# A change to a kernel

A Trainium2 kernel in raw Bass. Each change is traced through the code before it is run; then its result is given, and at the end why.

## The inputs

From the reference program:

~~~python
kernel_name = 'mk_vit_tower_d1_tok_img768_r4_924ded'
~~~

The reference program's inputs, by name, type and shape:

~~~text
x: float32 [8, 3, 128, 128]
L0_tok_gamma: float32 [3840]
L0_tok_beta: float32 [3840]
L0_tok_W: float32 [3840, 192]
L0_tok_b: float32 [192]
L0_attn_W_in: float32 [902, 192]
L0_attn_conv_w: float32 [512, 1, 4]
L0_attn_conv_b: float32 [512]
L0_attn_dt_bias: float32 [6]
L0_attn_A_log: float32 [6]
L0_attn_D_param: float32 [6]
L0_attn_norm_w: float32 [384]
L0_attn_W_out: float32 [192, 384]
L0_ffn_Ws: float32 [192, 9]
L0_ffn_bs: float32 [9]
L0_ffn_W1: float32 [9, 192, 768]
L0_ffn_b1: float32 [9, 768]
L0_ffn_W2: float32 [9, 768, 192]
L0_ffn_b2: float32 [9, 192]
~~~

## The kernel

This version passes the check below. Parts that the changes do not touch are left out, as marked.

~~~python
import concourse.bass as bass
from concourse import mybir
from contextlib import ExitStack
FP32 = mybir.dt.float32
I32 = mybir.dt.int32
U32 = mybir.dt.uint32
ALU = mybir.AluOpType
ACT = mybir.ActivationFunctionType
AX = mybir.AxisListType
P = 128
TOKENS, D = 512, 192
TILES = TOKENS // P
IMGS, SEQ = 8, 64
HALF = (slice(0, TOKENS // 2), slice(TOKENS // 2, TOKENS))
PATCH, CH = 16, 3
SHIFTS = 5
FEATS = PATCH * PATCH * CH * SHIFTS
EXT = PATCH + 2
KT = 8
QUADS = 4
QW = P // QUADS
DH = D // 2
DI, DS, NH, HD = 384, 64, 6, 64
NC4 = (DI + 2 * DS) // P
TAPS = 4
XB = (1, 2, 1, 2)
ZB = (5, 6, 7)
SB = (4, 0, 4, 0)
YB = ((3, 4), (1, 2))
OB = (0, 6, 3, 4)
SUMS = (5, 7)
TURN = (5, 7)
UB = (1, 2, 0, 6, 3, 4)
DB = (5, 2)
DC = DI // P
PAIR = (slice(0, 2), slice(2, 4))
NE, FF = 9, 768
NR = NE - 1
FC = FF // P
FG = FC // 2
KB = D - P
OVER = (TOKENS - 1) // P
SLOTS = NR + OVER
STEPS = TILES + NR
WARM = (3, 2, 2, 1)
LAST = 96
RANKS = 2 * P
COUNTS = RANKS + TILES * NR
TOKS = COUNTS + TILES * NR
EPS = 1e-5
C_ID, C_STRICT, C_CUM = 0, P, 2 * P
C_IOTA = C_CUM + SEQ
C_BEFORE = C_IOTA + 16
C_LANE = C_BEFORE + P
C_TOK = C_LANE + P
C_N = C_TOK + TILES + 1
V_GAMMA, V_BETA = 0, SHIFTS * KT
V_TOKB = 2 * SHIFTS * KT
V_CW = V_TOKB + D
V_CB = V_CW + NC4 * TAPS
V_DTB = V_CB + NC4
V_ALOG = V_DTB + NH
V_DPAR = V_ALOG + NH
V_NW = V_DPAR + NH
V_BS = V_NW + DI // P
V_MULT = V_BS + NE
V_N = V_MULT + KT
def vit_tower(nc, xT_d, wtok_d, const_d, vec_d, win_d, wout_d, ws_d, b2_d, w1a_d, w1b_d, w2_d, rows_d, base_d, out_d):
    ctx = ExitStack()
    with ctx:
        def sb(name, shape, dt=FP32):
            return ctx.enter_context(nc.sbuf_tensor(name, shape, dt))
        def sem(name):
            return ctx.enter_context(nc.semaphore(name))
# ... lines 75 to 96 left out
        def view(*dims):
            n = 1
            for d in dims:
                n *= d
            a = arena[:, place[0]:place[0] + n]
            place[0] += n
            if len(dims) == 2:
                a = a.rearrange("p (a b) -> p a b", b=dims[1])
            if len(dims) == 3:
                a = a.rearrange("p (a b c) -> p a b c", b=dims[1], c=dims[2])
            return a
# ... lines 108 to 114 left out
        Ct = view(TOKENS)
        zsT = view(DC, TOKENS)
        sq = view(DC, TOKENS)
        segr = view(TILES, DI)
        E = view(TILES, DI)
        xdt = view(TILES, DI)
        GTm = view(TILES, SEQ)
        M = view(TILES, NH * SEQ).rearrange("p t (h l) -> p t h l", l=SEQ)
# ... lines 123 to 146 left out
        ea = sb("ea", [P, NH])
        dcol = sb("dcol", [P, DC])
        skip = sb("skip", [P, DC, P])
        lg = sb("lg", [P, TILES, NE])
        ex = sb("ex", [P, TILES, NE])
# ... lines 152 to 158 left out
        earlier = sb("earlier", [P, TILES + 1, NR])
# ... lines 160 to 180 left out
        ps = ctx.enter_context(nc.psum_tensor("ps", [P, 8, 512], FP32))
        ident = cst[:, C_ID:C_ID + P]
        strict = cst[:, C_STRICT:C_STRICT + P]
        cum = cst[:, C_CUM:C_CUM + SEQ]
        iota = cst[:, C_IOTA:C_IOTA + NE]
        before = cst[:, C_BEFORE:C_BEFORE + P]
# ... lines 187 to 193 left out
        router_loaded = sem("router_loaded")
        expert_loaded = [sem(f"expert_loaded{i}") for i in range(NE)]
        overflow_loaded = sem("overflow_loaded")
        ones_set = sem("ones_set")
        eps_set = sem("eps_set")
        minus_half_set = sem("minus_half_set")
        mean_set = sem("mean_set")
        b1_loaded = sem("b1_loaded")
        b1_turned = sem("b1_turned")
        b1_ready = sem("b1_ready")
        b1_picked = sem("b1_picked")
        wout_scaled = sem("wout_scaled")
        seen_ready = sem("seen_ready")
        first_shift_ready = sem("first_shift_ready")
        wc_ready = sem("wc_ready")
        squares_ready = sem("squares_ready")
        square_rows_ready = sem("square_rows_ready")
        square_rows_copied = sem("square_rows_copied")
        sums_blanked = sem("sums_blanked")
        gamma_rows_ready = sem("gamma_rows_ready")
        gamma_rows_copied = sem("gamma_rows_copied")
        gamma_sums_ready = sem("gamma_sums_ready")
        beta_rows_ready = sem("beta_rows_ready")
        beta_rows_copied = sem("beta_rows_copied")
        beta_sums_ready = sem("beta_sums_ready")
        quad_rows_ready = sem("quad_rows_ready")
        pick_ready = sem("pick_ready")
        token_squares_ready = sem("token_squares_ready")
        csc_ready = sem("csc_ready")
        projected = sem("projected")
        centred_ready = sem("centred_ready")
        h_ready = sem("h_ready")
        bn_stats_ready = sem("bn_stats_ready")
        var_ready = sem("var_ready")
        eps_added = sem("eps_added")
        rstd_ready = sem("rstd_ready")
        u_ready = sem("u_ready")
        u_turned = sem("u_turned")
        uT_ready = [sem(f"uT_ready{i}") for i in range(2)]
        xbc_ready = sem("xbc_ready")
        last_tap_ready = sem("last_tap_ready")
        conv_ready = sem("conv_ready")
        conv_silu_ready = sem("conv_silu_ready")
        dt_projected = sem("dt_projected")
        dt_copied = sem("dt_copied")
        dt_turned = sem("dt_turned")
        z_ready = sem("z_ready")
        zs_ready = sem("zs_ready")
        dt_biased = sem("dt_biased")
        softplus_ready = sem("softplus_ready")
        a_ready = sem("a_ready")
        adt_ready = sem("adt_ready")
        stairs_ready = sem("stairs_ready")
        seg_ready = sem("seg_ready")
        decay_ready = sem("decay_ready")
        cb_ready = sem("cb_ready")
        cb_masked = sem("cb_masked")
        x_turned = sem("x_turned")
        dcol_ready = sem("dcol_ready")
        skip_ready = sem("skip_ready")
        xdt_ready = sem("xdt_ready")
        M_ready = sem("M_ready")
        y_ready = sem("y_ready")
        y_gated = sem("y_gated")
        y_squared = sem("y_squared")
        squares_added = sem("squares_added")
        y_sums_ready = sem("y_sums_ready")
        out_projected = sem("out_projected")
        u2_ready = sem("u2_ready")
        u2_turned = sem("u2_turned")
        u2T_ready = [sem(f"u2T_ready{i}") for i in range(2)]
        u2T_doubled = sem("u2T_doubled")
        logits_projected = sem("logits_projected")
        logits_copied = sem("logits_copied")
        logits_ready = sem("logits_ready")
        logits_less_max = sem("logits_less_max")
        exp_ready = sem("exp_ready")
        choice_ready = sem("choice_ready")
        shares_ready = sem("shares_ready")
        shares_turned = sem("shares_turned")
        coefT_ready = sem("coefT_ready")
        ranks_ready = sem("ranks_ready")
        shares_blanked = sem("shares_blanked")
        slots_ready = sem("slots_ready")
        slot_tokens_ready = sem("slot_tokens_ready")
        indices_ready = sem("indices_ready")
        targets_ready = sem("targets_ready")
        spare_slots_ready = sem("spare_slots_ready")
        spare_tokens_ready = sem("spare_tokens_ready")
        spare_targets_ready = sem("spare_targets_ready")
        overflow_known = sem("overflow_known")
        rows_stored = sem("rows_stored")
        base_stored = sem("base_stored")
        out_stored = sem("out_stored")
        rows_gathered = [sem(f"rows_gathered{i}") for i in range(NR)]
        base_gathered = [sem(f"base_gathered{i}") for i in range(4)]
        scattered = [sem(f"scattered{i}") for i in range(4)]
        rows_turned = sem("rows_turned")
        rowsT_ready = sem("rowsT_ready")
        hidden0_ready = sem("hidden0_ready")
        gelu0_ready = sem("gelu0_ready")
        hidden_ready = sem("hidden_ready")
        gelu_ready = sem("gelu_ready")
        down_ready = sem("down_ready")
        result_ready = sem("result_ready")
        biases_ready = sem("biases_ready")
        biases_added = sem("biases_added")
        dve_done = sem("dve_done")
        act_done = sem("act_done")
        def expert(j):
            return j + 1 if j < NR else 0
        def seen_rows(t):
            return P if t < KT - 1 else LAST
        def shifts(t):
            return tuple(range(SHIFTS)) if t < KT - 1 else (0, 1, 2, 4)
        def slot_pairs(t):
            return ((0, 2), (2, 2), (4, 1)) if t < KT - 1 else ((0, 2), (2, 1), (4, 1))
        def weights_landed(t):
            return 16 if t < KT - 1 else 32
        def pixels_landed(t):
            return 16 if t < KT - 2 else 32
        def l1_bank(j, f):
            return 2 * (j % 2) + f % 2
        def l1_cols(f):
            return slice(f // 2 * P, (f // 2 + 1) * P)
        def low_rows(src):
            return src.rearrange("k (g two m) -> two k g m", two=2, m=P)
        block = ctx.enter_context(nc.Block())
        @block.sync
        def _(sp):
            for t in range(KT):
                if t < KT - 1:
                    sp.dma_start(wtok[:, t], wtok_d[t]).then_inc(wtok_loaded[t], 16)
                else:
                    sp.dma_start(wtok[0:LAST, t, 0:3], wtok_d[t, 0:LAST, 0:3]).then_inc(wtok_loaded[t], 16)
                    sp.dma_start(wtok[0:LAST, t, 4], wtok_d[t, 0:LAST, 4]).then_inc(wtok_loaded[t], 16)
                if t % 2 == 0 and t < KT - 2:
                    sp.dma_start(xT[:, t:t + 2], xT_d[:, t:t + 2]).then_inc(x_loaded[t // 2], 16)
                elif t == KT - 2:
                    sp.dma_start(xT[:, t], xT_d[:, t]).then_inc(x_loaded[t // 2], 16)
                    sp.dma_start(xT[0:LAST, t + 1], xT_d[0:LAST, t + 1]).then_inc(x_loaded[t // 2], 16)
            sp.dma_start(cst[:], const_d).then_inc(consts_loaded, 16)
            sp.dma_start(win[:], win_d).then_inc(win_loaded, 16)
            sp.dma_start(wout[:], wout_d).then_inc(wout_loaded, 16)
            sp.dma_start(ws[:], ws_d).then_inc(router_loaded, 16)
            for q in range(QUADS):
                sp.dma_start(b2[q * QW:q * QW + NE], b2_d).then_inc(router_loaded, 16)
            sp.dma_start(b1r[:], w1b_d[:, KB]).then_inc(b1_loaded, 16)
            for e in range(NE):
                sp.dma_start(w1a[:, e], w1a_d[e]).then_inc(expert_loaded[e], 16)
                for half in range(2):
                    sp.dma_start(w1b[half * KB:(half + 1) * KB, e],
                                 low_rows(w1b_d[e, 0:KB])[half]).then_inc(expert_loaded[e], 16)
                sp.dma_start(w2[:, e], w2_d[e]).then_inc(expert_loaded[e], 16)
            sp.wait_ge(u2_ready, TILES)
            sp.dma_start(rows_d.rearrange("(i p) d -> p i d", p=P), u[:]).then_inc(rows_stored, 16)
            for i in range(TILES):
                sp.wait_ge(result_ready, i + 1)
                sp.dma_start(base_d[i * P:(i + 1) * P], h[:, i, 0:D + 1]).then_inc(base_stored, 16)
            sp.wait_ge(base_stored, 16 * TILES)
            sp.dma_start(out_d.rearrange("(i p) d -> p i d", p=P), h[:, :, 0:D]).then_inc(out_stored, 16)
            sp.wait_ge(overflow_known, 1)
            spare = sp.value_load(who_i[0:1, OVER:OVER + 1], min_val=0, max_val=OVER)
            for o in range(OVER):
                with sp.If(spare < OVER - o):
                    e = sp.value_load(who_i[0:1, o:o + 1], min_val=1, max_val=NR)
                    sp.wait_ge(down_ready, STEPS + o if o else TILES)
                    sp.dma_start(w1a[:, 0], w1a_d[bass.ds(e, 1)]).then_inc(overflow_loaded, 16)
                    for half in range(2):
                        low = w1b_d[bass.ds(e, 1), 0:KB].rearrange("o k f -> (o k) f")
                        sp.dma_start(w1b[half * KB:(half + 1) * KB, 0], low_rows(low)[half]).then_inc(overflow_loaded, 16)
                    sp.dma_start(w2[:, 0], w2_d[bass.ds(e, 1)]).then_inc(overflow_loaded, 16)
            sp.wait_ge(out_stored, 16)
        @block.gpsimd
        def _(pool):
            pool.memset(ones[:], 1.0).then_inc(ones_set, 1)
            pool.memset(eps[:], EPS).then_inc(eps_set, 1)
            pool.memset(minus_half[:], -0.5).then_inc(minus_half_set, 1)
            pool.memset(coef[:], 0.0).then_inc(shares_blanked, 1)
            pool.memset(mean[:], 1.0 / QW).then_inc(mean_set, 1)
            pool.wait_ge(consts_loaded, 16)
            pool.tensor_tensor(quad_rows[:], ident[:, 0:2], ident[:, QW:QW + 2], ALU.add).then_inc(quad_rows_ready, 1)
            for q in range(2, QUADS):
                pool.wait_ge(quad_rows_ready, q - 1)
                pool.tensor_tensor(quad_rows[:], quad_rows[:], ident[:, q * QW:q * QW + 2],
                                   ALU.add).then_inc(quad_rows_ready, 1)
            pool.wait_ge(quad_rows_ready, QUADS - 1)
            for k in range(2):
                pool.tensor_scalar(pick[:, k], ones[:], quad_rows[:, k:k + 1], None, ALU.mult).then_inc(pick_ready, 1)
            pool.wait_ge(vec_loaded, 16)
            pool.wait_ge(wout_loaded, 16)
            for c in range(DI // P):
                pool.tensor_scalar(wout[:, c], wout[:, c], vec[:, V_NW + c:V_NW + c + 1], None,
                                   ALU.mult).then_inc(wout_scaled, 1)
            pool.wait_ge(wout_scaled, DI // P)
            for b in range(2):
                r = slice(b * HD, (b + 1) * HD)
                if b:
                    pool.wait_ge(dcol_ready, b)
                pool.tensor_copy(dcol[r], vec[r, V_DPAR + b:V_DPAR + NH:2]).then_inc(dcol_ready, 1)
            pool.wait_ge(dcol_ready, 2)
            for c in range(DC):
                pool.tensor_scalar(skip[:, c], ident, dcol[:, c:c + 1], None, ALU.mult).then_inc(skip_ready, 1)
            def inverse_root(tiles):
                pool.tensor_tensor(rstd[:, tiles], var[:, tiles], minus_half[:, tiles], ALU.pow).then_inc(rstd_ready, 1)
            pool.wait_ge(minus_half_set, 1)
            pool.wait_ge(var_ready, 1)
            inverse_root(slice(0, TILES))
            pool.wait_ge(eps_added, 1)
            inverse_root(slice(0, TILES))
            pool.wait_ge(adt_ready, 1)
            for i in range(TILES):
                a = adt[:, i, :].unsqueeze(2).to_broadcast([P, NH, SEQ])
                c = cum.unsqueeze(1).to_broadcast([P, NH, SEQ])
                pool.tensor_tensor(segr[:, i].rearrange("p (h l) -> p h l", l=SEQ), c, a,
                                   ALU.mult).then_inc(stairs_ready, 1)
            for half in range(2):
                pool.wait_ge(var_ready, 2 + TILES + 3 * half)
                inverse_root(PAIR[half])
                pool.wait_ge(eps_added, 2 + half)
                inverse_root(PAIR[half])
            def gather(j):
                if j >= NR:
                    pool.wait_ge(rows_turned, j - NR + 1)
                pool.indirect_dma_start(xg[:, j % NR], None, rows_d,
                                        bass.IndirectOffsetOnAxis(ap=tok_u[:, j:j + 1], axis=0)
                                        ).then_inc(rows_gathered[j % NR], 16)
            def gather_base(j):
                if j >= 4:
                    pool.wait_ge(result_ready, TILES + j - 3)
                pool.indirect_dma_start(hb[:, j % 4], None, base_d,
                                        bass.IndirectOffsetOnAxis(ap=tok_u[:, j:j + 1], axis=0)
                                        ).then_inc(base_gathered[j % 4], 16)
            def scatter(j):
                pool.wait_ge(result_ready, TILES + j + 1)
                pool.indirect_dma_start(out_d, bass.IndirectOffsetOnAxis(ap=tok_w[:, j:j + 1], axis=0),
                                        y_s[:, j % 4], None, bounds_check=TOKENS - 1, oob_is_err=False
                                        ).then_inc(scattered[j % 4], 16)
            pool.wait_ge(rows_stored, 16)
            pool.wait_ge(indices_ready, 1)
            for j in range(NR):
                gather(j)
            pool.wait_ge(base_stored, 16 * TILES)
            for j in range(4):
                gather_base(j)
            pool.wait_ge(out_stored, 16)
            pool.wait_ge(targets_ready, 1)
            for j in range(NR):
                scatter(j)
                if j + 4 < NR:
                    gather_base(j + 4)
            pool.wait_ge(spare_targets_ready, 1)
            pool.wait_ge(overflow_known, 1)
            spare = pool.value_load(who_i[0:1, OVER:OVER + 1], min_val=0, max_val=OVER)
            for o in range(OVER):
                with pool.If(spare < OVER - o):
                    j = NR + o
                    gather(j)
                    gather_base(j)
                    scatter(j)
                    pool.wait_ge(scattered[j % 4], 16 * (j // 4 + 1))
            for n in range(4):
                pool.wait_ge(scattered[n], 16 * (NR // 4))
        @block.scalar
        def _(act):
            done = [0]
            def link(ins):
                done[0] += 1
                ins.then_inc(act_done, 1)
                act.wait_ge(act_done, done[0])
            def fetch_table(f):
                act.activation(table_out[:], ones[:, 0:1], f)
            act.dma_start(vec[:], vec_d).then_inc(vec_loaded, 16)
            act.wait_ge(ones_set, 1)
            fetch_table(ACT.Exp)
            act.wait_ge(vec_loaded, 16)
            def first_shift(t):
                n = seen_rows(t)
                act.wait_ge(wtok_loaded[t], weights_landed(t))
                act.activation(wc[0:n, t, 0:D], wtok[0:n, t, 0], ACT.Copy,
                               scale=vec[0:n, V_GAMMA + t:V_GAMMA + t + 1]).then_inc(first_shift_ready, 1)
            first_shift(0)
            for t in range(KT):
                n = seen_rows(t)
                if t + 1 < KT:
                    first_shift(t + 1)
                act.wait_ge(x_loaded[t // 2], pixels_landed(t))
                act.activation(xT2[0:n, t], xT[0:n, t], ACT.Square).then_inc(squares_ready, 1)
            act.wait_ge(square_rows_ready, 1)
            act.activation(square_rows[:], ps[:, 5], ACT.Copy).then_inc(square_rows_copied, 1)
            act.wait_ge(gamma_rows_ready, 1)
            act.activation(part[:, 0:D], ps[:, 4, 0:D], ACT.Copy).then_inc(gamma_rows_copied, 1)
            act.wait_ge(gamma_sums_ready, 1)
            act.activation(csc[:, 0:D], ps[:, 4, D:2 * D], ACT.Copy).then_inc(csc_ready, 1)
            act.wait_ge(beta_rows_ready, 1)
            act.activation(beta_rows[:], ps[:, 6, 0:2 * D], ACT.Copy).then_inc(beta_rows_copied, 1)
            act.wait_ge(b1_turned, 1)
            act.activation(b1[:], ps[:, 6, 0:NE * FC].rearrange("p (f e) -> p e f", e=NE), ACT.Copy).then_inc(b1_ready, 1)
            act.activation(ea[:], vec[:, V_ALOG:V_ALOG + NH], ACT.Exp).then_inc(a_ready, 1)
            for half, bank in enumerate((0, 2)):
                act.wait_ge(u_turned, half + 1)
                act.activation(uT[0:DH, 0, HALF[half]], ps[0:DH, bank, HALF[0]], ACT.Copy).then_inc(uT_ready[half], 1)
            def last_tap(n):
                c = (n + 3) % NC4
                act.wait_ge(xbc_ready, n + 1)
                act.activation(acc[:, c], ps[:, c], ACT.Identity,
                               bias=vec[:, V_CB + c:V_CB + c + 1],
                               scale=vec[:, V_CW + c * TAPS + TAPS - 1:V_CW + c * TAPS + TAPS]
                               ).then_inc(last_tap_ready, 1)
            def silu_conv(n):
                c = (n + 3) % NC4
                act.wait_ge(conv_ready, n + 1)
                if c == 3:
                    act.activation(acc[0:DS, c], acc[0:DS, c], ACT.Silu).then_inc(conv_silu_ready, 1)
                    act.activation(Ct[0:DS, :], acc[DS:P, c], ACT.Silu).then_inc(conv_silu_ready, 1)
                else:
                    act.activation(acc[:, c], acc[:, c], ACT.Silu).then_inc(conv_silu_ready, 1)
            def silu_z(c):
                act.wait_ge(z_ready, c + 1)
                act.activation(zsT[:, c], ps[:, ZB[c]], ACT.Silu).then_inc(zs_ready, 1)
            last_tap(0)
            act.wait_ge(dt_projected, 1)
            act.activation(part[:, 0:P], ps[:, 4, 0:P], ACT.Copy).then_inc(dt_copied, 1)
            last_tap(1)
            act.wait_ge(dt_biased, 1)
            link(act.activation(dta[:], dtx[:], ACT.Abs))
            link(act.activation(dta[:], dta[:], ACT.Exp, scale=-1.0))
            act.activation(dta[:], dta[:], ACT.Ln, bias=1.0).then_inc(softplus_ready, 1)
            last_tap(2)
            last_tap(3)
            for n in range(NC4):
                silu_conv(n)
            def decay(i):
                act.wait_ge(seg_ready, i + 1)
                act.activation(E[:, i], ps[:, SB[i], 0:DI], ACT.Exp).then_inc(decay_ready, 1)
            for i in range(TILES):
                decay(i)
            for c in range(DC):
                silu_z(c)
            def square_gated(half):
                for c in range(DC):
                    act.wait_ge(y_gated, half * DC + c + 1)
                    act.activation(sq[:, c, HALF[half]], acc[:, c, HALF[half]], ACT.Square).then_inc(y_squared, 1)
            square_gated(0)
            square_gated(1)
            fetch_table(ACT.Exp)
            def keep_turned2(half):
                act.wait_ge(u2_turned, half + 1)
                act.activation(uT[:, 0, HALF[half]], ps[:, TURN[0], HALF[0]], ACT.Copy).then_inc(u2T_ready[half], 1)
            def double_turned(half):
                act.wait_ge(u2T_ready[half], 2)
                act.activation(uT[KB:P, 1, HALF[half]], uT[0:KB, 1, HALF[half]], ACT.Copy).then_inc(u2T_doubled, 1)
            keep_turned2(0)
            double_turned(0)
            keep_turned2(1)
            act.wait_ge(logits_projected, 1)
            act.activation(part[:, 0:P], ps[:, TURN[0], 0:P], ACT.Copy).then_inc(logits_copied, 1)
            double_turned(1)
            act.wait_ge(logits_less_max, 1)
            act.activation(ex[:], lg[:], ACT.Exp).then_inc(exp_ready, 1)
            fetch_table(ACT.Gelu)
            def hidden0(f):
                act.wait_ge(hidden0_ready, f // 2 + 1)
                act.activation(hT0[:, f], ps[:, UB[f]], ACT.Gelu, bias=b1[:, 0, f:f + 1]).then_inc(gelu0_ready, 1)
            def hidden(j, bias):
                act.wait_ge(hidden_ready, j + 1)
                if j >= 2:
                    act.wait_ge(down_ready, TILES + j - 1)
                for f in range(FC):
                    last = act.activation(hT[:, j % 2, f * P:(f + 1) * P], ps[:, l1_bank(j, f), l1_cols(f)], ACT.Gelu,
                                          bias=bias[:, f:f + 1])
                last.then_inc(gelu_ready, 1)
            act.wait_ge(b1_ready, 1)
            for f in range(FC):
                hidden0(f)
                if f == 1:
                    act.wait_ge(shares_turned, 1)
                    act.activation(coefT[:], ps[:, TURN[1], P:2 * P], ACT.Copy).then_inc(coefT_ready, 1)
            for j in range(NR):
                hidden(j, b1[:, j + 1])
            spare = act.value_load(who_i[0:1, OVER:OVER + 1], min_val=0, max_val=OVER)
            for o in range(OVER):
                with act.If(spare < OVER - o):
                    e = act.value_load(who_i[0:1, o:o + 1], min_val=1, max_val=NR)
                    act.wait_ge(gelu_ready, NR + o)
                    act.activation(b1_over[:], b1[:, bass.ds(e, 1)].rearrange("p o f -> p (o f)"),
                                   ACT.Copy).then_inc(b1_picked, 1)
                    act.wait_ge(b1_picked, o + 1)
                    hidden(NR + o, b1_over)
        @block.vector
        def _(dve):
            done = [0]
            def link(ins):
                done[0] += 1
                ins.then_inc(dve_done, 1)
                dve.wait_ge(dve_done, done[0])
            moments_done = [0]
            def moments(i, h_written):
                dve.wait_ge(h_ready, h_written)
                dve.bn_stats(bns[:, i], h[:, i, 0:D]).then_inc(bn_stats_ready, 1)
                moments_done[0] += 1
            vars_done = [1]
            def variances(tiles):
                for n, i in enumerate(tiles):
                    dve.wait_ge(bn_stats_ready, moments_done[0] - len(tiles) + n + 1)
                    dve.bn_aggr(bna[:, i], bns[:, i]).then_inc(var_ready, 1)
                vars_done[0] += len(tiles)
                dve.wait_ge(var_ready, vars_done[0])
                r = slice(tiles[0], tiles[-1] + 1)
                dve.tensor_scalar(var[:, r], bna[:, r, 1], EPS, None, ALU.add).then_inc(eps_added, 1)
            def normalise(tiles, roots, normed):
                dve.wait_ge(rstd_ready, roots)
                for i in tiles:
                    dve.tensor_scalar(u[:, i], h[:, i, 0:D], bna[:, i, 0:1], rstd[:, i:i + 1],
                                      ALU.subtract, ALU.mult).then_inc(normed, 1)
# ... lines 609 to 611 left out
            for t in range(KT):
                n = seen_rows(t)
                dve.wait_ge(first_shift_ready, t + 1)
                for s in shifts(t)[1:]:
# ... lines 616 to 620 left out
                    else:
                        ins.then_inc(wc_ready, 1)
            dve.wait_ge(projected, 1)
            link(dve.tensor_scalar(neg_mean[:], ps[:, 0:TILES, D], -1.0 / FEATS, None, ALU.mult))
            link(dve.tensor_tensor(square[:], neg_mean[:], neg_mean[:], ALU.mult))
            def centred(i):
                dve.scalar_tensor_tensor(h[:, i, 0:D], csc[:, 0:D], neg_mean[:, i:i + 1], ps[:, i, 0:D],
                                         ALU.mult, ALU.add).then_inc(centred_ready, 1)
            def scaled(i):
                dve.wait_ge(centred_ready, i + 1)
                dve.scalar_tensor_tensor(h[:, i, 0:D], h[:, i, 0:D], rstd[:, i:i + 1], ps[:, 5, 0:D],
                                         ALU.mult, ALU.add).then_inc(h_ready, 1)
# ... lines 633 to 655 left out
            def conv(n):
                c = (n + 3) % NC4
                dve.wait_ge(last_tap_ready, n + 1)
                for k in range(1, TAPS):
                    w = vec[:, V_CW + c * TAPS + TAPS - 1 - k:V_CW + c * TAPS + TAPS - k]
                    a3 = acc[:, c].rearrange("p (b l) -> p b l", l=SEQ)[:, :, k:]
                    p3 = ps[:, c].rearrange("p (b l) -> p b l", l=SEQ)[:, :, 0:SEQ - k]
                    ins = dve.scalar_tensor_tensor(a3, p3, w, a3, ALU.mult, ALU.add)
                    if k < TAPS - 1:
                        link(ins)
                    else:
                        ins.then_inc(conv_ready, 1)
# ... lines 668 to 687 left out
            def mix(i):
                dve.wait_ge(decay_ready, i + 1)
                g = GTm[:, i].unsqueeze(1).to_broadcast([P, NH, SEQ])
                dve.tensor_tensor(M[:, i], E[:, i].rearrange("p (h l) -> p h l", l=SEQ), g, ALU.mult).then_inc(M_ready, 1)
            def times_dt(i):
                dve.wait_ge(x_turned, i + 1)
                dve.tensor_tensor(xdt[:, i].rearrange("p (h d) -> p h d", d=HD),
                                  ps[:, XB[i], 0:DI].rearrange("p (h d) -> p h d", d=HD),
                                  dt[:, i].unsqueeze(2).to_broadcast([P, NH, HD]), ALU.mult).then_inc(xdt_ready, 1)
            def by_image(a):
                return a.rearrange("p (i b l) -> p i b l", b=2, l=SEQ)
            def gate(half):
                dve.wait_ge(y_ready, 2 * half + 2)
                dve.wait_ge(zs_ready, DC)
                for c in range(DC):
                    y = ps[:, YB[half][0]:YB[half][1] + 1, c * P:(c + 1) * P].rearrange("p b (i l) -> p i b l", l=SEQ)
                    dve.tensor_tensor(by_image(acc[:, c, HALF[half]]), y, by_image(zsT[:, c, HALF[half]]),
                                      ALU.mult).then_inc(y_gated, 1)
            def add_squares(half):
                for c in range(1, DC):
                    dve.wait_ge(y_squared, half * DC + c + 1)
                    ins = dve.tensor_tensor(sq[:, 0, HALF[half]], sq[:, 0, HALF[half]], sq[:, c, HALF[half]], ALU.add)
                    if c < DC - 1:
                        link(ins)
                    else:
                        ins.then_inc(squares_added, 1)
            def gated_variance(half):
                dve.wait_ge(y_sums_ready, half + 1)
                dve.tensor_scalar(var[:, PAIR[half]], ps[:, SUMS[half], 0:2], 1.0 / DI, EPS,
                                  ALU.mult, ALU.add).then_inc(var_ready, 1)
                vars_done[0] += 1
                dve.wait_ge(var_ready, vars_done[0])
# ... lines 720 to 728 left out
            def mixed(i):
                dve.wait_ge(out_projected, i + 1)
                dve.scalar_tensor_tensor(h[:, i, 0:D], ps[:, OB[i], 0:D], rstd[:, i:i + 1], h[:, i, 0:D],
                                         ALU.mult, ALU.add).then_inc(h_ready, 1)
            def keep_turned2(half):
                dve.wait_ge(u2_turned, half + 1)
                dve.tensor_copy(uT[0:KB, 1, HALF[half]], ps[0:KB, TURN[1], HALF[0]]).then_inc(u2T_ready[half], 1)
# ... lines 736 to 759 left out
            def wide(a):
                return a.unsqueeze(2).to_broadcast([P, TILES, NE])
# ... lines 762 to 765 left out
            def wide_r(a):
                return a.unsqueeze(2).to_broadcast([P, TILES, NR])
# ... lines 768 to 790 left out
            for i in range(TILES):
                dve.tensor_scalar(pos1[:, i], slot_lanes, rank[:, i:i + 1], None, ALU.is_equal).then_inc(slots_ready, 1)
            tok1 = ps[:, TURN[0], TOKS:TOKS + NR]
            dve.wait_ge(slot_tokens_ready, 1)
            dve.tensor_scalar(tok_u[:, 0:NR], tok1, -1.0, 0.0, ALU.add, ALU.max).then_inc(indices_ready, 1)
            def targets(n, tok, ready):
                link(dve.tensor_scalar(tok_f[:, n], tok, 0.0, cst[:, C_TOK + TILES:C_TOK + TILES + 1],
                                       ALU.is_equal, ALU.mult))
                link(dve.scalar_tensor_tensor(tok_f[:, n], tok, -1.0, tok_f[:, n], ALU.add, ALU.add))
                dve.tensor_copy(tok_w[:, n], tok_f[:, n]).then_inc(ready, 1)
            link(dve.tensor_scalar(tot[:], earlier[:, TILES], 1.0 / P, None, ALU.mult))
            targets(slice(0, NR), tok1, targets_ready)
            link(dve.tensor_tensor(gate_first[:], p4[:], oh[:, :, 0], ALU.mult))
# ... lines 804 to 819 left out
            def spare_slots():
# ... lines 821 to 824 left out
                link(dve.tensor_copy(rank_u[:], rank[:]))
                link(dve.tensor_scalar(rank_hi[:], rank_u[:].bitcast(I32), 7, None, ALU.arith_shift_right))
                link(dve.tensor_scalar(rank_lo[:], rank_u[:].bitcast(I32), P - 1, None, ALU.bitwise_and))
                link(dve.tensor_copy(f_lo[:], rank_lo[:]))
                link(dve.tensor_tensor(place4[:], place4[:], rank_hi[:], ALU.add))
# ... lines 830 to 833 left out
                for i in range(TILES):
                    dve.tensor_scalar(pos1[:, i], slot_lanes, f_lo[:, i:i + 1], None, ALU.is_equal).then_inc(spare_slots_ready, 1)
            def first_result(i):
                dve.wait_ge(down_ready, i + 1)
                dve.wait_ge(biases_added, i + 1)
                dve.scalar_tensor_tensor(h[:, i, 0:D], ps[:, DB[i % 2], 0:D], coef[:, i, 0:1], h[:, i, 0:D],
                                         ALU.mult, ALU.add).then_inc(result_ready, 1)
            def gathered(j):
                dve.wait_ge(rows_turned, j + 1)
                if j >= 2:
                    dve.wait_ge(hidden_ready, j - 1)
                dve.tensor_copy(xr[:, j % 2, 0], ps[:, 6 + j % 2, 0:P]).then_inc(rowsT_ready, 1)
                for half in range(2):
                    dve.tensor_copy(xr[half * KB:(half + 1) * KB, j % 2, 1],
                                    ps[0:KB, 6 + j % 2, P:2 * P]).then_inc(rowsT_ready, 1)
            def result(j):
                dve.wait_ge(down_ready, TILES + j + 1)
                if j >= 4:
                    dve.wait_ge(scattered[j % 4], 16 * (j // 4))
                b = hb[:, j % 4]
                dve.wait_ge(base_gathered[j % 4], 16 * (j // 4 + 1))
                dve.scalar_tensor_tensor(y_s[:, j % 4], ps[:, 4 + j % 2, 0:D], b[:, D:D + 1], b[:, 0:D],
                                         ALU.mult, ALU.add).then_inc(result_ready, 1)
# ... lines 857 to 877 left out
        def _(pe):
            mm = pe.matmul
            def quad(n, total, rows, bank, cols, lhs, rhs):
                q = n % QUADS
                return mm(ps[q * QW:q * QW + rows, bank, cols], lhs, rhs,
                          start=(n < QUADS), stop=(n >= total - QUADS), skip_group_check=True,
                          tile_position=(0, q * QW))
            n_beta = sum(len(slot_pairs(t)) for t in range(KT))
            betas_done = [0]
            def beta_sums(chunks):
                for t in chunks:
                    pe.wait_ge(wtok_loaded[t], weights_landed(t))
                    n = seen_rows(t)
                    for s, wide in slot_pairs(t):
                        c = V_BETA + s * KT + t
                        last = quad(betas_done[0], n_beta, wide, 6, slice(0, wide * D),
                                    vec[0:n, c:c + (wide - 1) * KT + 1:KT], wtok[0:n, t, s:s + wide])
                        betas_done[0] += 1
                return last
            def gamma_sums(chunks):
                for t in chunks:
                    pe.wait_ge(wc_ready, t + 1)
                    n = seen_rows(t)
                    last = quad(t, KT, QW, 4, slice(0, D), ones[0:n, 0:QW], wc[0:n, t, 0:D])
                return last
            def square_sums(chunks):
                for t in chunks:
                    pe.wait_ge(squares_ready, t + 1)
                    n = seen_rows(t)
                    last = quad(t, KT, QW, 5, slice(0, TOKENS),
                                vec[0:n, V_MULT + t:V_MULT + t + 1].to_broadcast([n, QW]), xT2[0:n, t])
                return last
            def project(t, tiles):
                pe.wait_ge(wc_ready, t + 1)
                pe.wait_ge(x_loaded[t // 2], pixels_landed(t))
                n = seen_rows(t)
                for i in tiles:
                    last = mm(ps[:, i, 0:D + 1], xT[0:n, t, i * P:(i + 1) * P], wc[0:n, t], start=(t == 0),
                              stop=(t == KT - 1), skip_group_check=True)
                return last
            def dummy(bank, n):
                mm(ps[:, bank, 0:n], mean[:], ones[:, 0:1].to_broadcast([P, n]), start=True, stop=True)
            def keep_warm(n, bank):
                for _ in range(n):
                    dummy(bank, TOKENS)
# ... lines 923 to 940 left out
            mm(ps[:, 4, D:2 * D], mean[:], part[:, 0:D], start=True, stop=True).then_inc(gamma_sums_ready, 1)
            project(KT - 1, (TILES - 1,)).then_inc(projected, 1)
            pe.wait_ge(square_rows_copied, 1)
            for i in range(TILES):
# ... lines 945 to 957 left out
            for f in range(FC):
                last = pe.transpose(ps[:, 6, f * NE:(f + 1) * NE], b1r[:, f * P:(f + 1) * P], ident[0:NE, 0:NE])
            last.then_inc(b1_turned, 1)
            pe.wait_ge(bn_stats_ready, 1)
            keep_warm(WARM[2], 7)
            def turn(half, produced, parts, banks, turned):
                for i in (2 * half, 2 * half + 1):
                    pe.wait_ge(produced, i + 1)
                    for k, cols in enumerate(parts):
                        last = pe.transpose(ps[0:cols.stop - cols.start, banks[k], i % 2 * P:(i % 2 + 1) * P],
                                            u[:, i, cols], ident)
                last.then_inc(turned, 1)
            pe.wait_ge(consts_loaded, 16)
# ... lines 971 to 973 left out
            for n in range(NC4):
# ... lines 975 to 988 left out
                if n == 2:
                    pe.wait_ge(dt_copied, 1)
                    pe.transpose(ps[:, 5, 0:P], part[:, 0:P], ident).then_inc(dt_turned, 1)
            pe.wait_ge(dt_biased, 1)
            for c in range(DC):
                for k in range(2):
                    last = mm(ps[:, ZB[c]], win[:, k, c * P:(c + 1) * P], uT[0:DH, k], start=(k == 0), stop=(k == 1))
                last.then_inc(z_ready, 1)
            def segments(i):
                pe.wait_ge(stairs_ready, i + 1)
                if i >= 2:
                    pe.wait_ge(decay_ready, i - 1)
                mm(ps[:, SB[i], 0:DI], strict, segr[:, i], start=True, stop=True).then_inc(seg_ready, 1)
            def turn_x(i):
                if i >= 2:
                    pe.wait_ge(xdt_ready, i - 1)
                for c in range(DC):
                    last = pe.transpose(ps[:, XB[i], c * P:(c + 1) * P], acc[:, c, i * P:(i + 1) * P], ident)
                last.then_inc(x_turned, 1)
            def skip_term(half):
                for b in range(2):
                    for c in range(DC):
                        x = acc[:, c, HALF[half]].rearrange("p (i b l) -> p i b l", b=2, l=SEQ)[:, :, b]
                        mm(ps[:, YB[half][b], c * P:(c + 1) * P].rearrange("p (i l) -> p i l", l=SEQ), skip[:, c], x,
                           start=(c == 0), stop=False, skip_group_check=True)
            def ssd(i):
                pe.wait_ge(M_ready, i + 1)
                pe.wait_ge(xdt_ready, i + 1)
                for n in range(NH):
                    out = slice(n % 2 * HD, (n % 2 + 1) * HD)
                    cols = n // 2 * P + i % 2 * SEQ
                    for b in range(2):
                        r = slice(b * SEQ, (b + 1) * SEQ)
                        last = mm(ps[out, YB[i // 2][b], cols:cols + SEQ], xdt[r, i, n * HD:(n + 1) * HD], M[r, i, n],
                                  start=False, stop=True, skip_group_check=True, tile_position=(b * SEQ, n % 2 * HD))
                last.then_inc(y_ready, 1)
            def y_sums(half):
                pe.wait_ge(squares_added, half + 1)
                for n in range(2):
                    i = 2 * half + n
                    last = mm(ps[:, SUMS[half], n:n + 1], sq[:, 0, i * P:(i + 1) * P], ones[:, 0:1], start=True, stop=True)
                last.then_inc(y_sums_ready, 1)
            def out_projection(i):
                pe.wait_ge(y_gated, (i // 2 + 1) * DC)
                for c in range(DC):
                    last = mm(ps[:, OB[i], 0:D], acc[:, c, i * P:(i + 1) * P], wout[:, c],
                              start=(c == 0), stop=(c == DC - 1))
                last.then_inc(out_projected, 1)
            pe.wait_ge(conv_silu_ready, 2)
# ... lines 1038 to 1050 left out
            turn_x(3)
            pe.wait_ge(skip_ready, DC)
            pe.wait_ge(cb_masked, 2)
            pe.wait_ge(decay_ready, 3)
# ... lines 1055 to 1061 left out
            ssd(3)
            pe.wait_ge(wout_scaled, DC)
            y_sums(0)
            out_projection(0)
# ... lines 1066 to 1072 left out
            def turn_rows(j):
                pe.wait_ge(rows_gathered[j % NR], 16 * (j // NR + 1))
                if j >= 2:
                    pe.wait_ge(rowsT_ready, 3 * (j - 1))
                b = 6 + j % 2
                pe.transpose(ps[:, b, 0:P], xg[:, j % NR, 0:P], ident)
                pe.transpose(ps[0:KB, b, P:2 * P], xg[:, j % NR, P:D], ident).then_inc(rows_turned, 1)
            def hidden0_high(f, half):
                mm(ps[:, UB[f], HALF[half]], w1a[:, 0, f * P:(f + 1) * P], uT[:, 0, HALF[half]],
                   start=(half == 0), stop=False, skip_group_check=True)
            def hidden0_low(g):
                pe.wait_ge(u2T_doubled, 2)
                for half in range(2):
                    r = slice(half * KB, (half + 1) * KB)
                    last = mm(ps[:, UB[2 * g + half]], w1b[r, 0, g], uT[r, 1], start=False, stop=True,
                              skip_group_check=True, tile_position=(half * KB, 0))
                last.then_inc(hidden0_ready, 1)
            def down0(i):
                if i >= 2:
                    pe.wait_ge(result_ready, i - 1)
                for f in range(FC):
                    if i == 0:
                        pe.wait_ge(gelu0_ready, f + 1)
                    last = mm(ps[:, DB[i % 2], 0:D], hT0[:, f, i * P:(i + 1) * P], w2[:, 0, f],
                              start=(f == 0), stop=(f == FC - 1))
                last.then_inc(down_ready, 1)
# ... lines 1099 to 1117 left out
            def down(j):
                pe.wait_ge(gelu_ready, j + 1)
                pe.wait_ge(result_ready, TILES + j - 1)
                for f in range(FC):
                    last = mm(ps[:, 4 + j % 2, 0:D], hT[:, j % 2, f * P:(f + 1) * P], w2[:, expert(j), f],
                              start=(f == 0), stop=(f == FC - 1))
                last.then_inc(down_ready, 1)
# ... lines 1125 to 1143 left out
            pe.wait_ge(logits_copied, 1)
            mm(logit_rows, part[:, 0:P], ident.rearrange("p (t e) -> p t e", e=QW)[:, :, 0:NE],
               start=False, stop=True, skip_group_check=True).then_inc(logits_ready, 1)
            hidden0_high(2, 1)
# ... lines 1148 to 1157 left out
            pe.wait_ge(shares_ready, 1)
            pe.transpose(ps[:, TURN[1], P:2 * P], coef[:].rearrange("p t e -> p (t e)"), ident).then_inc(shares_turned, 1)
            hidden0_low(1)
            for i in range(TILES):
# ... lines 1162 to 1198 left out
def kernel(**inputs):
# ... lines 1200 to 1203 left out
    def wrap(rows):
        full = np.zeros((KT * P,) + rows.shape[1:], rows.dtype)
        full[:rows.shape[0]] = rows
        return np.moveaxis(full.reshape((KT, P) + rows.shape[1:]), 1, 0)
# ... lines 1208 to 1213 left out
    def spread(v):
        v = v.reshape((PATCH, PATCH, SHIFTS, CH) + v.shape[1:])
        out = np.zeros((SHIFTS, EXT, CH, EXT) + v.shape[4:], v.dtype)
        for s, (r, c) in enumerate(offset):
            out[s, r:r + PATCH, :, c:c + PATCH] = np.swapaxes(v[:, :, s], 1, 2)
        out = np.moveaxis(out, 0, 3)
        return wrap(out.reshape((EXT * CH * EXT, SHIFTS) + v.shape[4:]))
# ... lines 1221 to 1223 left out
    def rows(v):
        return np.broadcast_to(v.reshape(1, -1), (P, v.size))
    def cols(v):
        v = v.reshape(-1, P, v.size // v.shape[0])
        return v.transpose(1, 0, 2).reshape(P, -1)
    seen = np.zeros((EXT, CH, EXT), np.float32)
# ... lines 1230 to 1243 left out
    w1a = a["L0_ffn_W1"][:, 0:P]
    w1b = np.concatenate([a["L0_ffn_W1"][:, P:], a["L0_ffn_b1"][:, None]], 1)
    w2 = a["L0_ffn_W2"].reshape(NE, FC, P, D).transpose(0, 2, 1, 3)
    k, m = np.arange(P)[:, None], np.arange(P)[None, :]
    same = k // SEQ == m // SEQ
    const = np.concatenate([k == m, same & (k > m),
                            k % SEQ <= np.arange(SEQ)[None, :],
                            np.broadcast_to(np.arange(16), (P, 16)), k < m,
                            np.broadcast_to(m, (P, P)), k + 1 + P * np.arange(TILES + 1)[None, :]],
                           1).astype(np.float32)
    data = dict(xT=xT, wtok=wtok, const=const, vec=vec, win=win, wout=wout, ws=ws, b2=a["L0_ffn_b2"],
# ... lines 1255 to 1257 left out
    for name, v in data.items():
        arrays[name + "_dram"] = np.ascontiguousarray(v)
        args.append(nc.dram_tensor(name + "_dram", v.shape, mybir.dt.from_np(v.dtype), kind="ExternalInput").ap())
    args.append(nc.dram_tensor("expert_rows", (TOKENS, D), FP32, kind="Internal").ap())
    args.append(nc.dram_tensor("token_base", (TOKENS, D + 1), FP32, kind="Internal").ap())
    args.append(nc.dram_tensor("out", (TOKENS, D), FP32, kind="ExternalOutput").ap())
# ... lines 1264 to 1267 left out
~~~

## The check

Each version is built for the chip and then run in the instruction-level simulator with its race detector on. The run must end, and the outputs must be finite and agree with the reference within bounds. A version can fail by a data race, a semaphore race, a deadlock, NaN or inf, wrong values, a read of memory that it has not written, or a refusal by the build. The simulator fills memory that was never written with NaN and refuses most reads of bytes that still belong to an earlier tile.

## Change 1, to the kernel above

~~~diff
--- before.py
+++ after.py
@@ -391,16 +391,17 @@
                 if b:
                     pool.wait_ge(dcol_ready, b)
                 pool.tensor_copy(dcol[r], vec[r, V_DPAR + b:V_DPAR + NH:2]).then_inc(dcol_ready, 1)
-            pool.wait_ge(dcol_ready, 2)
-            for c in range(DC):
-                pool.tensor_scalar(skip[:, c], ident, dcol[:, c:c + 1], None, ALU.mult).then_inc(skip_ready, 1)
             def inverse_root(tiles):
                 pool.tensor_tensor(rstd[:, tiles], var[:, tiles], minus_half[:, tiles], ALU.pow).then_inc(rstd_ready, 1)
+            pool.wait_ge(dcol_ready, 2)
             pool.wait_ge(minus_half_set, 1)
             pool.wait_ge(var_ready, 1)
             inverse_root(slice(0, TILES))
+            for c in range(DC):
+                pool.tensor_scalar(skip[:, c], ident, dcol[:, c:c + 1], None, ALU.mult).then_inc(skip_ready, 1)
             pool.wait_ge(eps_added, 1)
             inverse_root(slice(0, TILES))
+            pool.wait_ge(projected, 1)
             pool.wait_ge(adt_ready, 1)
             for i in range(TILES):
                 a = adt[:, i, :].unsqueeze(2).to_broadcast([P, NH, SEQ])
~~~

### Trace

1. Hunk inventory, one hunk, all on the Pool queue.
 - `pool.wait_ge(dcol_ready, 2)` now stands after the `inverse_root` definition, still after both `dcol` copies.
 - The DC = 3 `skip` products (read `ident`, `dcol[:, c:c+1]`; write `skip[:, c]`; increment `skip_ready`) move from before the first `inverse_root` to between the first and second.
 - `pool.wait_ge(projected, 1)` is added before `pool.wait_ge(adt_ready, 1)`.
 - No shape, bank, buffer or index changes.

2. Does `skip` still read a finished `dcol`? The copies run for b = 0 (partitions 0-63) and b = 1 (64-127), each `.then_inc(dcol_ready, 1)`, with `wait_ge(dcol_ready, 1)` between. The total is 2. The wait for 2 precedes the first `inverse_root`, hence the products. The Trainium skill's GPSIMD page warns that consecutive Pool instructions are no barrier between cores, so this wait matters; it still stands ahead of the reader. `ident` is in `cst`, covered by `pool.wait_ge(consts_loaded, 16)` at the top of the queue.

3. Are the moved writes safe against other users? `skip = sb("skip", [P, DC, P])` and `dcol = sb("dcol", [P, DC])` are own tensors, not arena views, so a later write lands on no reused bytes. The printed reader is PE's `skip_term`, which uses `skip[:, c]`; PE has `pe.wait_ge(skip_ready, DC)` after `turn_x(3)`. Three increments, c = 0, 1, 2, reach 3 only when all products complete. The threshold agrees.

4. Does delaying `skip_ready` close a cycle? The products now need `var_ready >= 1`. The printed DVE path to the early statistics begins with `dve.wait_ge(projected, 1)`, and PE increments `projected` on `project(KT - 1, (TILES - 1,))`, far ahead of its `skip_ready` wait in PE program order. The line that gives the first `var_ready` increment is in the left-out range 633 to 655, but Pool already waited for it before any of its later work: the old `inverse_root` had the same wait. `vars_done = [1]` agrees with one increment before `variances`. PE's `skip_ready` wait comes after `turn_x(3)`, which needs convolution results, which need `uT_ready`, `u_turned` and normalised `u`, hence `rstd_ready` from both inverse roots. So PE reaches that wait only after the products have been passed on the Pool queue. No edge runs back.

5. Are the two roots still ordered? The first reads `var` after `var_ready` 1 and increments `rstd_ready` to 1; the second waits `eps_added` 1 and gives 2. The printed `scaled(i)` reads `rstd` and then feeds `h_ready`, `moments`, `bn_stats_ready`, `variances` and `eps_added`. Overwriting `rstd` after `eps_added` 1 therefore follows the earlier reads and the first write. The products between touch neither `rstd`, `var` nor `minus_half`. `wait_ge(minus_half_set, 1)` remains in front of the first root.

6. Can different increments meet the new `projected` wait? One increment is printed, by PE; lines 923 to 940 are left out, so another cannot be excluded from the print alone. DVE's own wait for `projected` uses the same value 1 and then reads all four `ps[:, 0:TILES, D]` columns, which is sound only if the increment marks the last projection. No clear is printed. A second waiter on a monotone semaphore takes nothing from the first.

7. Can the new wait hang? `adt_ready`, the next wait, descends from `dt_biased` work, after projection. Pool reaches it after `eps_added`, which needs h values computed from the projection, so `projected` is already at 1. PE needs nothing from Pool below this point to raise it: the printed prerequisites of `project` are `wc_ready` and `x_loaded`. The wait is redundant.

8. Is `segr`, an arena view, exposed to earlier tenants? Its writes still follow `adt_ready`, and now one wait more; ordering only gets stronger. The products kept their operands and engine, all in SBUF, with ordinary [P, 1] scalars starting at partition 0, so legality is unchanged.

9. Weighing: the riskiest new point is the three `skip` products placed behind `var_ready`, read by PE under `pe.wait_ge(skip_ready, DC)`, which closes the data side; the PE order in step 4 closes the deadlock side. The residue is the unseen lines for `var_ready` and any further `projected` increment. The forecast is that the run ends with correct outputs.

Verdict before the run: it passes the check (chance of passing: 95 in 100).

### Result

The version passed the check. It also gave the right result on a Trainium2 chip.

## Why change 1 passed

A near version failed with a data race:

~~~text
RaceCondition: Serialization hazard (Pool instruction with Q7 core 0 reading SBUF partitions 64-79 then Pool instruction with Q7 core 4 reading SBUF partitions 64-79): the earlier instruction is Pool instruction #20 and engine Pool is only synchronized with Pool instructions through #19 when the current instruction issues; two Q7 cores both reading, or both writing, the same 16 SBUF partitions at the same time can corrupt data and hang the Pool engine (seen on trn2 hardware). Make the Pool engine wait for the earlier instruction's completion before it issues the current one.
Earlier instruction:
[cut]
~~~

From that version to this one:

~~~diff
--- before.py
+++ after.py
@@ -394,8 +394,8 @@
             def inverse_root(tiles):
                 pool.tensor_tensor(rstd[:, tiles], var[:, tiles], minus_half[:, tiles], ALU.pow).then_inc(rstd_ready, 1)
+            pool.wait_ge(dcol_ready, 2)
             pool.wait_ge(minus_half_set, 1)
             pool.wait_ge(var_ready, 1)
             inverse_root(slice(0, TILES))
-            pool.wait_ge(dcol_ready, 2)
             for c in range(DC):
                 pool.tensor_scalar(skip[:, c], ident, dcol[:, c:c + 1], None, ALU.mult).then_inc(skip_ready, 1)
~~~

The weak place is the first `inverse_root`, which the change makes the next compute instruction after the second `dcol` copy. With b = 1 that copy reads `vec` partitions 64-127. Q7 cores are counted from the operand's start partition, so its core 0 reads 64-79. `inverse_root` reads `var` and `minus_half` from partition 0, so its core 4 reads 64-79. No bytes are shared between the two, so a search for a read after a write misses it.

The line that keeps it right is `pool.wait_ge(dcol_ready, 2)`, which stands before `inverse_root(slice(0, TILES))`. In the near version it stood after that call. The waits left ahead, `minus_half_set` and `var_ready`, do not wait for the copy. The message's core 0 and core 4, both reading 64-79, fit exactly this pair. The message's listing is cut, but its instruction #20 must be the copy: no other Pool compute instruction in the printed block has an operand that starts at partition 64.

The deciding rule, that two Pool cores must not read the same 16 partitions at once, comes from the message. The GPSIMD page supplies that consecutive Pool instructions are no barrier between cores. Before the change the same wait stood ahead of the `skip` products, and so ahead of the first root too.

The trace in hindsight. Step 2 decided it, but only in part: it placed the wait for 2 before the first root, yet justified it by `dcol` bytes alone. The collision of the b = 1 copy with the root on partitions 64-79 is not considered. Step 9 is false in "the riskiest new point is the three `skip` products placed behind `var_ready`": it is the first `inverse_root` directly behind the copy, closed by `dcol_ready` 2. A recount gives two copies, three products, roots 1 and 2. Steps 4 to 6 lean on left-out lines for the first `var_ready` and possible further `projected` increments; the passing run shows no deadlock or semaphore race there in the simulator.

To carry over. When Pool instructions are reordered, check each new neighbour of an instruction that starts at a partition other than 0: count its cores from that start, and find a completion wait or an explicit drain before an instruction in which a different core reads the same 16 partitions that it reads, or writes the same 16 that it writes, even if both only read.
